# A change to a kernel

A Trainium2 kernel in raw Bass. Each change is traced through the code before it is run; then its result is given, and at the end why.

## The inputs

The reference program's inputs, by name, type and shape:

~~~text
L0_attn_x: float32 [4, 512, 128]
L0_attn_W_in: float32 [128, 128]
L0_attn_b_in: float32 [128]
L0_attn_log_A: float32 [128]
L0_attn_B_vec: float32 [128]
L0_attn_C: float32 [128, 128]
L0_attn_D: float32 [128]
L0_ffn_w_gate: float32 [352, 128]
L0_ffn_w_up: float32 [352, 128]
L0_ffn_w_down: float32 [128, 352]
L1_attn_Wq: float32 [128, 1024]
L1_attn_Wk: float32 [128, 1024]
L1_attn_Wv: float32 [128, 1024]
L1_attn_pre_proj: float32 [16, 16]
L1_attn_post_proj: float32 [16, 16]
L1_attn_mem_k: float32 [16, 16, 64]
L1_attn_mem_v: float32 [16, 16, 64]
L1_attn_Wo: float32 [1024, 128]
L1_attn_bo: float32 [128]
L1_ffn_w12: float32 [8, 256, 128]
L1_ffn_w3: float32 [8, 128, 128]
L1_ffn_shared_w1: float32 [512, 128]
L1_ffn_shared_w2: float32 [512, 128]
L1_ffn_shared_w3: float32 [128, 512]
L1_ffn_router_w: float32 [8, 128]
L1_ffn_expert_bias: float32 [8]
~~~

## The kernel

This version passes the check below. Parts that the changes do not touch are left out, as marked.

~~~python
import concourse.bass as bass
from concourse import mybir
from contextlib import ExitStack
F32 = mybir.dt.float32
I32 = mybir.dt.int32
BF16 = mybir.dt.bfloat16
ALU = mybir.AluOpType
ACT = mybir.ActivationFunctionType
AX = mybir.AxisListType
P = 128
B, T, D = 4, 512, 128
TT = T // P
FI, QB = 352, 16
FCH = [(0, 128), (128, 128), (256, 96)]
H, DH, MEM, TOPK = 16, 64, 16, 64
C = H * DH // P
NE, RH, SH = 8, 128, 4
UNITS = NE + SH
W = MEM + T
NT = [MEM + P * (t + 1) for t in range(TT)]
OFF = [sum(NT[:t]) for t in range(TT)]
STOT = sum(NT)
HEADS = B * H
TURNS = [(t, jt) for jt in range(TT) for t in range(jt, TT)]
DOWN = 2.0 ** -64
HIDDEN = -2.0 ** -4
LOW = -3e38
REST = 0x7FFFFFFF
WIN = 8
AIM = TOPK - 0.5
GAIN = 0.7
BELOW = -16.0
SAMPLE = (48, 128)
EPS = 1e-5
def mix_jobs():
    return iter(range(10))
def unit(i):
    return divmod(i, UNITS)
def mixed_layers_kernel(nc, xT, W_in, b_in, log_A, B_vec, Cm, Dv, w_gate, w_up, w_down, WqT, WkT, WvT,
                        pre, post, memkT, memvT, Wo, bo, w12T, w3T, s1T, s2T, s3T, rwT, ebias, steer, outT):
    ctx = ExitStack()
    with ctx:
        def sb(name, shape, dt=F32):
            return ctx.enter_context(nc.sbuf_tensor(name, shape, dt))
        def pb(name, cols):
            return ctx.enter_context(nc.psum_tensor(name, [P, cols], F32))
        names = {}
        def sem(name):
            if name not in names:
                names[name] = ctx.enter_context(nc.semaphore(name))
            return names[name]
        ident = sb("ident", [P, P])
# ... lines 53 to 56 left out
        earlier = sb("earlier", [P, NE, NE])
# ... lines 58 to 68 left out
        wq_s = sb("wq_s", [P, C, D])
        wk_s = sb("wk_s", [P, C, D])
        wv_s = sb("wv_s", [P, C, D])
        wo_s = sb("wo_s", [P, C, D])
        pre_s = sb("pre_s", [P, C, H])
        post_s = sb("post_s", [P, C, H])
        mk_s = sb("mk_s", [P, C, MEM])
        mv_s = sb("mv_s", [P, C, MEM])
        mixed = sb("mixed", [P, C, 4, D])
        AT = sb("AT", [P, H, D])
        G = sb("G", [P, H, MEM])
        Bw = sb("Bw", [P, H, D])
        Um = sb("Um", [P, 2, D])
        w12_s = sb("w12_s", [P, NE, 2 * RH])
        w3_s = sb("w3_s", [P, NE, D])
# ... lines 84 to 99 left out
        Y = [sb(f"Y{i}", [P, W]) for i in range(2)]
        U_st = [turned[:, 3 + i, :].rearrange("p (t d) -> p t d", t=TT) for i in range(2)]
        PT = turned[:, 0:3, :].rearrange("p i n -> p (i n)")[:, 0:P * len(TURNS)]
# ... lines 103 to 106 left out
        h_tok = [x[:, :, :].rearrange("p t n -> p (t n)")[:, 0:TT * FI].rearrange("p (t f) -> p t f", t=TT) for x in Sx + Ex]
        work = sb("work", [P, TT, W])
        qe = work[:, :, :].rearrange("p t n -> p (t n)")[:, 0:TT * FI]
        mixed_flat = mixed[:, :, :, :].rearrange("p c k d -> p (c k d)")
        def tiles_of(flat):
            return [flat[:, OFF[t]:OFF[t] + NT[t]] for t in range(TT)]
        y = [tiles_of(mixed_flat[:, STOT * i:STOT * i + STOT]) for i in range(2)]
# ... lines 114 to 124 left out
        away = sb("away", [P, TT])
        away2 = sb("away2", [P, TT])
        flips = sb("flips", [P, TT], I32)
# ... lines 128 to 141 left out
        RT = B * TT
# ... lines 143 to 154 left out
        bE = pb("bE", 512)
        bFGI = pb("bFGI", 1536)
        bF, bG, bI = (bFGI[:, 512 * i:512 * i + 512] for i in range(3))
        bH = pb("bH", 512)
# ... lines 159 to 161 left out
        octo = quad + [bE[:, :], bF, bG, bH[:, :]]
        block = ctx.enter_context(nc.Block())
        mm = nc.tensor.matmul
        loads = {
# ... lines 166 to 168 left out
                      for i, w in enumerate((w_gate, w_up))]
                     + [(wg_raw[0:96, i, 2, :], w[256:352, :]) for i, w in enumerate((w_gate, w_up))]
                     + [(wd_raw[:, :], w_down)],
            "w_qk": [(wq_s[:, :, :], WqT), (wk_s[:, :, :], WkT), (mk_s[:, :, :], memkT)]
                    + [(pre_s[64 * i:64 * i + 64, :, :], pre[i:i + 1, :, :].rearrange("a c k -> a (c k)")
                        .broadcast_to((64, C * H)).rearrange("p (c k) -> p c k", c=C)) for i in range(2)],
            "w_vo": [(wv_s[:, :, :], WvT), (wo_s[:, :, :], Wo), (mv_s[:, :, :], memvT)]
                    + [(post_s[64 * i:64 * i + 64, :, :], post[i:i + 1, :, :].rearrange("a c k -> a (c k)")
                        .broadcast_to((64, C * H)).rearrange("p (c k) -> p c k", c=C)) for i in range(2)],
            "w_moe": [(w12_s[:, :, :], w12T), (w3_s[:, :, :], w3T), (s1_s[:, :], s1T), (s2_s[:, :], s2T),
                      (s3_s[:, :, :], s3T), (rw_s[:, :], rwT), (eb_s[:, :], ebias.broadcast_to((P, NE)))],
        }
        LOADED = {k: 16 * len(v) for k, v in loads.items()}
        @block.sync
        def _(sp):
            for b in range(B):
                sp.dma_start(xr[:, b, :], xT[b, :, :]).then_inc(sem(f"x_loaded{b}"), 16)
            for key in ("w_small", "w_qk", "w_fp4", "w_vo", "w_moe"):
                for dst, src in loads[key]:
                    sp.dma_start(dst, src).then_inc(sem(key), 16)
            for b in range(B):
                sp.wait_ge(sem("out_ready"), b + 1)
                sp.dma_start(outT[b, :, :], xc[:, b, :]).then_inc(sem("stored"), 16)
            sp.wait_ge(sem("stored"), 16 * B)
        @block.tensor
        def _(pe):
            jobs = mix_jobs()
            def mix(k=1):
                for _ in range(k):
                    j = next(jobs)
                    pe.wait_ge(sem("mix_ready"), C * j + 1)
                    if j:
                        pe.wait_ge(sem("mix_copied"), j)
                    for i in range(1 if j < 9 else 2):
                        for c in range(C):
                            pe.wait_ge(sem("mix_ready"), C * j + c + 1)
                            if j < 8:
                                last = mm(bH[:, :], (wk_s if j < 4 else wv_s)[:, c, :], mixed[:, c, :, :], start=c == 0, stop=c == C - 1)
                            elif j == 8:
                                last = mm(bH[:, 0:H * MEM], wq_s[:, c, :], mixed[:, c, 0:2, :], start=c == 0, stop=c == C - 1)
                            else:
                                last = mm(bH[:, i * P:i * P + P], mixed[:, c, i, :], wo_s[:, c, :], start=c == 0, stop=c == C - 1)
                            if j < 9:
                                last.then_inc(sem("mix_used"), 1)
                    pe.drain().then_inc(sem("mix_done"), 1)
            def means(q, sequences):
                for b in sequences:
                    if q == 0:
                        pe.wait_ge(sem(f"x_loaded{b}"), 16)
                    elif q < 3:
                        pe.wait_ge(sem("res_ready"), B * (q - 1) + b + 1)
                    else:
                        pe.wait_ge(sem("sum_taken"), b + 1)
                    mm(quad[b], mean_w[:, :], xr[:, b, :], start=True, stop=True).then_inc(sem("ln_mean"), 1)
            def deviations(q):
                for b in range(B):
                    pe.wait_ge(sem("ln_sq"), B * q + b + 1)
                    for t in range(TT):
                        last = mm(quad[b][:, t:t + 1], sq[:, b, t * P:t * P + P], mean_w[:, 0:1], start=True, stop=True)
                    last.then_inc(sem("ln_var"), 1)
                for b in range(B):
                    pe.wait_ge(sem("ln_diag"), B * q + b + 1)
                    mm(quad[b], ones_w[:, :], diag[:, b, :], start=True, stop=True).then_inc(sem("ln_wide"), 1)
            pe.wait_ge(sem("const_ready"), 1)
            means(0, range(B))
            deviations(0)
            pe.wait_ge(sem("w_small"), LOADED["w_small"])
            for b in range(B):
                pe.wait_ge(sem("ln_out"), b + 1)
                mm(quad[b], win_s[:, :], xn[:, b, :], start=True, stop=True).then_inc(sem("u_done"), 1)
            mix(3)
            for b in range(B):
                pe.wait_ge(sem("scan_done"), b + 1)
                if b == 3:
                    pe.wait_ge(sem("res_ready"), 1)
                mm(octo[4 + b % 3], c_s[:, :], xc[:, b, :], start=True, stop=True).then_inc(sem("y_ssm"), 1)
            pe.wait_ge(sem("wq4_ready"), 1)
            pe.wait_ge(sem("ident_ready"), 1)
# ... lines 247 to 257 left out
                for t in range(TT):
                    last = nc.tensor.transpose(quad[b][:, t * P:t * P + P], xn[:, b, t * P:t * P + P], ident[:, :])
                last.then_inc(sem("xt_done"), 1)
            mix(1)
            for b in range(B):
                pe.wait_ge(sem("xq_ready"), b + 1)
                if b == 3:
                    pe.wait_ge(sem("xqT_copied"), 1)
                for t in range(TT):
                    last = nc.tensor.transpose(octo[4 + b % 3][:, t * P:t * P + P], xc[:, b, t * P:t * P + P], ident[:, :])
                last.then_inc(sem("xqT_done"), 1)
                if b < 2:
                    mix(1)
            def gate_up(b):
                pe.wait_ge(sem("xqT_copied"), b + 1)
                for t in range(TT):
                    i = TT * b + t
                    if i >= 2:
                        pe.wait_ge(sem("h_tok_done"), i - 1)
                    mm(quad[i % 2][:, 0:FI], sq[:, b, t * P:t * P + P], guT[:, 0, :], start=True, stop=True)
                    mm(quad[2 + i % 2][:, 0:FI], sq[:, b, t * P:t * P + P], guT[:, 1, :], start=True, stop=True).then_inc(sem("gu_done"), 1)
            gate_up(0)
            mix(1)
            for b in range(B):
                if b < B - 1:
                    gate_up(b + 1)
                    mix(1)
                pe.wait_ge(sem("hq_ready"), b + 1)
                for k, (o, n) in enumerate(FCH):
                    if b and k == 0:
# ... lines 288 to 296 left out
                last.then_inc(sem("down_done"), 1)
            means(2, (B - 1,))
            deviations(2)
            pe.wait_ge(sem("mix_copied"), 10)
            def keys(g):
                b, h = divmod(g, H)
                if g >= 4:
                    pe.wait_ge(sem("u_copied"), g - 3)
                elif g:
                    pe.wait_ge(sem("y_copied"), g)
                mm(bE[:, :], AT[:, h, :], xn[:, b, :], start=True, stop=True).then_inc(sem("y_done"), 1)
            def projected(g):
                b, h = divmod(g, H)
                pe.wait_ge(sem("y_copied"), min(g + 4, HEADS))
                for jt in range(TT):
                    done = mm(bE[:, jt * P:jt * P + P], xn[:, b, jt * P:jt * P + P], Bw[:, h, :], start=True, stop=True)
                done.then_inc(sem("projected"), 1)
            def scores(g):
# ... lines 315 to 320 left out
                for t in range(TT):
# ... lines 322 to 326 left out
                    else:
                        mm(scores_in[3][:, 0:MEM], x_t, k[:, 0:MEM], start=True, stop=True).then_inc(sem("s_done"), 1)
                        last = mm(scores_in[3][:, MEM:W], x_t, k[:, MEM:W], start=True, stop=True)
                    if t in (1, 3):
                        last.then_inc(sem("s_done"), 1)
            def turn_weights(g):
                pe.wait_ge(sem("spread_ready"), g + 1)
                for k, (t, jt) in enumerate(TURNS):
                    a = MEM + jt * P
                    last = mm(bFGI[:, k * P:k * P + P], Ex[g % 2][:, t, a:a + P], spread[:, t, :], start=True, stop=True)
                last.then_inc(sem("turned_all"), 1)
# ... lines 338 to 350 left out
            def found(g):
                pe.wait_ge(sem("pick_ready"), g + 1)
                mm(hits_in, ones_w[:, 0:1], pick[:, :, :], start=True, stop=True).then_inc(sem("hits_ready"), 1)
            def memory_values(b):
                pe.wait_ge(sem("mem_ready"), H * (b + 1))
                for i in range(2):
                    for t in range(TT):
                        last = nc.tensor.transpose(bFGI[:, i * T + t * P:i * T + t * P + P], mem_w[:, t, 8 * i:8 * i + 8, :], ident[:, :])
                last.then_inc(sem("memT_done"), 1)
                pe.wait_ge(sem("memT_copied"), b + 1)
                for i in range(2):
                    last = mm(bH[:, :], Um[:, i, :], memT[:, i, :], start=False, stop=i == 1)
                last.then_inc(sem("att_done"), 1)
# ... lines 364 to 389 left out
            def up(i):
# ... lines 391 to 401 left out
                mm(quad[i % 2], w1, xn[:, b, :], start=True, stop=True)
                mm(quad[2 + i % 2], w2, xn[:, b, :], start=True, stop=True).then_inc(sem("mo_up"), 1)
                if u == SH - 2:
                    pe.wait_ge(sem("gates_ready"), b + 1)
# ... lines 406 to 420 left out
        @block.scalar
        def _(act):
            cp = ACT.Copy
            jobs = mix_jobs()
            def mix_copy(k=1):
                for _ in range(k):
                    j = next(jobs)
                    act.wait_ge(sem("mix_done"), j + 1)
                    four = bH[:, :].rearrange("p (h d) -> p h d", h=4)
                    if j < 4:
                        last = nc.scalar.activation(AT[:, 4 * j:4 * j + 4, :], four, cp, scale=float(DH) ** -0.5)
                    elif j < 8:
                        last = nc.scalar.activation(Bw[:, 4 * j - 16:4 * j - 12, :], four, cp)
                    elif j == 8:
                        last = nc.scalar.activation(G[:, :, :], bH[:, 0:H * MEM].rearrange("p (h m) -> p h m", h=H), cp, scale=float(DH) ** -0.5)
                    else:
                        last = nc.scalar.activation(Um[:, :, :], bH[:, 0:2 * P].rearrange("p (i d) -> p i d", i=2), cp)
                    last.then_inc(sem("mix_copied"), 1)
            def squares(q, sequences):
                for b in sequences:
                    act.wait_ge(sem("ln_xc"), B * q + b + 1)
                    nc.scalar.activation(sq[:, b, :], xc[:, b, :], ACT.Square).then_inc(sem("ln_sq"), 1)
            def diagonals(q):
                for b in range(B):
                    act.wait_ge(sem("ln_inv"), B * q + b + 1)
                    nc.scalar.activation(rstd[:, TT * b:TT * b + TT], rstd[:, TT * b:TT * b + TT], ACT.Sqrt)
                    act.drain()
                    for t in range(TT):
                        last = nc.scalar.activation(diag[:, b, t * P:t * P + P], ident[:, :], cp, scale=rstd[:, TT * b + t:TT * b + t + 1])
                    last.then_inc(sem("ln_diag"), 1)
            act.wait_ge(sem("ident_ready"), 1)
            squares(0, range(B))
            diagonals(0)
            act.wait_ge(sem("w_small"), LOADED["w_small"])
            nc.scalar.activation(negA[:, :], vecs[:, 1:2], ACT.Exp).then_inc(sem("expA"), 1)
            act.wait_ge(sem("bB_ready"), 1)
            for b in range(B):
                act.wait_ge(sem("u_done"), b + 1)
                nc.scalar.activation(sq[:, b, :], quad[b], ACT.Identity, scale=vecs[:, 2:3], bias=bB[:, :]).then_inc(sem("scan_in_ready"), 1)
            mix_copy(3)
            act.wait_ge(sem("w4_turned"), 1)
            for i in range(2):
                nc.scalar.activation(guT[:, i, :], quad[i][:, 0:FI], cp)
# ... lines 464 to 468 left out
            for b in range(B):
                act.wait_ge(sem("xt_done"), b + 1)
                nc.scalar.activation(xc[:, b, :], quad[b], cp).then_inc(sem("x_tok_ready"), 1)
            mix_copy(1)
            for b in range(B):
                act.wait_ge(sem("xqT_done"), b + 1)
                nc.scalar.activation(sq[:, b, :], octo[4 + b % 3], cp).then_inc(sem("xqT_copied"), 1)
                if b < 2:
                    mix_copy(1)
            def silus(b):
                for i in range(TT * b, TT * b + TT):
                    act.wait_ge(sem("gu_done"), i + 1)
                    nc.scalar.activation(hsilu[:, i % 2, :], quad[i % 2][:, 0:FI], ACT.Silu).then_inc(sem("hsilu_ready"), 1)
            silus(0)
            mix_copy(1)
            for b in range(B):
                if b < B - 1:
                    silus(b + 1)
                    mix_copy(1)
                for k, (o, n) in enumerate(FCH):
                    act.wait_ge(sem("hqT_done"), 3 * b + k + 1)
                    nc.scalar.activation(hqT[0:n, b % 2, k, :], octo[4 + k][0:n, :], cp).then_inc(sem("hqT_copied"), 1)
            squares(2, range(B))
            diagonals(2)
            def key_copy(g):
                act.wait_ge(sem("y_done"), g + 1)
                if g >= 2:
                    act.wait_ge(sem("s_done"), 3 * (g - 1))
                nc.scalar.activation(Y[g % 2][:, MEM:W], bE[:, :], cp).then_inc(sem("y_copied"), 1)
            def first_tally(g):
                act.wait_ge(sem("fetched"), TT * (g + 1))
                act.wait_ge(sem("thr0_ready"), g + 1)
                for t in range(2, TT):
                    last = nc.scalar.activation(unread[1][:, OFF[t]:OFF[t] + NT[t]], Sx[g % 2][:, t, 0:NT[t]], ACT.Sign, bias=cf[g % 2][:, 0, t:t + 1],
                                                accum_out=above[:, t:t + 1])
                last.then_inc(sem("tallied0_last"), 1)
            def tally(g):
                act.wait_ge(sem("nthr1_ready"), g + 1)
                for t in range(TT):
                    last = nc.scalar.activation(unread[0][:, OFF[t]:OFF[t] + NT[t]], Sx[g % 2][:, t, 0:NT[t]], ACT.Sign, bias=nthr[g % 2][0][:, t:t + 1],
                                                accum_out=signs[:, t:t + 1])
                last.then_inc(sem("tallied"), 1)
            def count(g):
                act.wait_ge(sem("nthr2_ready"), g + 1)
                for t in range(TT):
                    last = nc.scalar.activation(unread[2][:, OFF[t]:OFF[t] + NT[t]], Sx[g % 2][:, t, 0:NT[t]], ACT.Sign, bias=nthr[g % 2][1][:, t:t + 1],
                                                accum_out=over[g % 2][:, t:t + 1])
                last.then_inc(sem("counted"), 1)
            def weigh(g):
                if g >= 2:
                    act.wait_ge(sem("turned_all"), g - 1)
                    act.wait_ge(sem("mem_ready"), g - 1)
                act.wait_ge(sem("nmax_ready"), g + 1)
                for t in range(TT):
                    nc.scalar.activation(Ex[g % 2][:, t, 0:NT[t]], Sx[g % 2][:, t, 0:NT[t]], ACT.Exp,
                                         bias=nmax[g % 2][:, t:t + 1], scale=1 / DOWN).then_inc(sem("exp_done"), 1)
            def turned_copy(g):
                act.wait_ge(sem("turned_all"), g + 1)
                if g:
                    act.wait_ge(sem("pv_done"), g)
                nc.scalar.activation(PT, bFGI[:, 0:P * len(TURNS)], cp).then_inc(sem("pt_copied"), 1)
            def value_copy(g):
                act.wait_ge(sem("projected"), g + 1)
                if g >= 2:
                    act.wait_ge(sem("pv_done"), g - 1)
                nc.scalar.activation(U_st[g % 2], bE[:, :].rearrange("p (t d) -> p t d", t=TT), cp).then_inc(sem("u_copied"), 1)
            def memory_copies(b):
                act.wait_ge(sem("memT_done"), b + 1)
                nc.scalar.activation(memT, bFGI[:, 0:2 * T].rearrange("p (i n) -> p i n", i=2), cp).then_inc(sem("memT_copied"), 1)
# ... lines 538 to 570 left out
        def _(dve):
            V = nc.vector
# ... lines 573 to 600 left out
            def centre(q, sequences):
                for b in sequences:
                    dve.wait_ge(sem("ln_mean"), B * q + b + 1)
                    V.tensor_tensor(xc[:, b, :], xr[:, b, :], quad[b], ALU.subtract).then_inc(sem("ln_xc"), 1)
            def scale(q):
                for b in range(B):
                    r = rstd[:, TT * b:TT * b + TT]
                    dve.wait_ge(sem("ln_var"), B * q + b + 1)
                    V.tensor_scalar(r, quad[b][:, 0:TT], EPS, None, ALU.add)
                    dve.drain()
                    V.reciprocal(r, r).then_inc(sem("ln_inv"), 1)
                for b in range(B):
                    dve.wait_ge(sem("ln_wide"), B * q + b + 1)
                    V.tensor_tensor(xn[:, b, :], xc[:, b, :], quad[b], ALU.mult).then_inc(sem("ln_out"), 1)
            centre(0, range(B))
            scale(0)
            dve.wait_ge(sem("w_small"), LOADED["w_small"])
# ... lines 618 to 627 left out
            dve.wait_ge(sem("w_fp4"), LOADED["w_fp4"])
# ... lines 629 to 643 left out
            def down_add(b):
                dve.wait_ge(sem("down_done"), b + 1)
                V.tensor_tensor(xr[:, b, :], xr[:, b, :], bE[:, :], ALU.add).then_inc(sem("res_ready"), 1)
# ... lines 647 to 659 left out
            dve.wait_ge(sem("w_moe"), LOADED["w_moe"])
            dve.wait_ge(sem("masks_ready"), 1)
            def free_for_fetch(g):
                if g >= 2:
                    dve.wait_ge(sem("exp_done"), TT * (g - 1))
                    dve.wait_ge(sem("counted"), g - 1)
            def fetch(g, tiles):
                for t in tiles:
                    if t != 1:
                        dve.wait_ge(sem("s_done"), 3 * g + (1, 0, 2, 3)[t])
                    V.tensor_tensor_reduce(out=Sx[g % 2][:, t, 0:NT[t]], in0=scores_in[t], in1=causal[:, W - NT[t]:W], scale=DOWN, scalar=LOW,
                                           op0=ALU.add, op1=ALU.max, accum_out=rmax[g % 2][:, t:t + 1]).then_inc(sem("fetched"), 1)
            def measure_first(g):
                dve.wait_ge(sem("fetched"), TT * g + 1)
                V.tensor_reduce(size[g % 2][:, 0:1], Sx[g % 2][:, 0, MEM:MEM + SAMPLE[0]], AX.X, ALU.add, apply_absolute_value=True)
            def measure_others(g):
                dve.wait_ge(sem("fetched"), TT * g + 4)
                V.tensor_reduce(size[g % 2][:, 1:TT], Sx[g % 2][:, 1:TT, MEM:MEM + SAMPLE[1]], AX.X, ALU.add,
                                apply_absolute_value=True).then_inc(sem("sized"), 1)
            def tally(g):
                dve.wait_ge(sem("thr0_ready"), g + 1)
                for t in range(2):
                    last = V.tensor_scalar(unread[1][:, OFF[t]:OFF[t] + NT[t]], Sx[g % 2][:, t, 0:NT[t]], cf[g % 2][:, 0, t:t + 1], 0.0, ALU.is_ge, ALU.add,
                                           accum_out=above[:, t:t + 1])
                last.then_inc(sem("tallied0"), 1)
            def flip(g):
                dve.wait_ge(sem("counted"), g + 1)
                V.tensor_tensor(away[:, :], over[g % 2][:, :], steer_s[:, 5, :], ALU.add).then_inc(sem("away_ready"), 1)
                dve.wait_ge(sem("away_ready"), g + 1)
                V.tensor_scalar(flips[:, :], away[:, :].bitcast(I32), REST, None, ALU.bitwise_or).then_inc(sem("flips_ready"), 1)
                dve.wait_ge(sem("flips_ready"), g + 1)
                for t in (3, 2, 1, 0):
                    dve.wait_ge(sem("y_ready"), TT * g + 4 - t)
                    V.tensor_scalar(near[t].bitcast(I32), y[g % 2][t].bitcast(I32), flips[:, t:t + 1], None, ALU.bitwise_xor).then_inc(sem("flipped"), 1)
            def nearest(g, tiles):
                for t in tiles:
                    dve.wait_ge(sem("flipped"), TT * g + 4 - t)
                    last = V.max(top[:, t, :], near[t])
                last.then_inc(sem("topped"), 1)
            def read_hits(g):
                dve.wait_ge(sem("hits_ready"), g + 1)
                with nc.allow_low_precision(reason="whole numbers up to 512"):
                    V.tensor_reduce(hits[:, TT:TT + 1], hits_in[:, :, 0:WIN], AX.XY, ALU.add).then_inc(sem("hits_added"), 1)
                    V.tensor_reduce(hits[:, 0:TT], hits_in, AX.X, ALU.add).then_inc(sem("hits_read"), 1)
# ... lines 704 to 736 left out
            def keep(g):
                for t in range(TT):
                    dve.wait_ge(sem("exp_done"), TT * g + t + 1)
                    V.scalar_tensor_tensor(Ex[g % 2][:, t, 0:NT[t]], y[g % 2][t], yk[:, t:t + 1], Ex[g % 2][:, t, 0:NT[t]],
                                           ALU.is_ge, ALU.mult, accum_out=rsum[:, t:t + 1]).then_inc(sem("kept"), 1)
                dve.wait_ge(sem("kept"), TT * (g + 1))
                V.reciprocal(rinv[g % 2][:, :], rsum[:, :]).then_inc(sem("p_ready"), 1)
            def take_sum(b):
                dve.wait_ge(sem("att_done"), b + 1)
                V.scalar_tensor_tensor(xr[:, b, :], bH[:, :], vecs[:, 4:5], xr[:, b, :], ALU.add, ALU.add).then_inc(sem("sum_taken"), 1)
            def pick_tops(g):
                dve.wait_ge(sem("topped"), 2 * g + 2)
                V.tensor_tensor(picked_top[:, :, :], pick[:, :, 0:WIN], top[:, :, :], ALU.mult).then_inc(sem("top_picked"), 1)
            def add_tops(g):
                dve.wait_ge(sem("top_picked"), g + 1)
                V.tensor_reduce(vk[:, :], picked_top[:, :, :], AX.X, ALU.add).then_inc(sem("vk_ready"), 1)
            def last_kept(g):
                dve.wait_ge(sem("vk_ready"), g + 1)
                V.tensor_tensor(yk[:, :].bitcast(I32), vk[:, :].bitcast(I32), flips[:, :], ALU.bitwise_xor).then_inc(sem("yk_ready"), 1)
# ... lines 756 to 808 left out
            def weigh_experts(b):
                rows = slice(TT * b, TT * b + TT)
                V.scalar_tensor_tensor(gate[:, :, :], rank[:, :, :], 2.0, score[:, rows, :], ALU.is_lt, ALU.mult)
                dve.drain()
                high, middle, low = (gates[:, rows, NE * i:NE * i + NE] for i in range(3))
                V.tensor_copy(high, gate[:, :, :])
                dve.drain()
                V.tensor_tensor(gate[:, :, :], gate[:, :, :], high, ALU.subtract)
                dve.drain()
                V.tensor_copy(middle, gate[:, :, :])
                dve.drain()
                V.tensor_tensor(low, gate[:, :, :], middle, ALU.subtract).then_inc(sem("gates_ready"), 1)
            dve.wait_ge(sem("score_ready"), 1)
            def add_out(b):
                dve.wait_ge(sem("mo_down"), UNITS * (b + 1))
                V.tensor_tensor(xc[:, b, :], xr[:, b, :], octo[6 + b % 2], ALU.add).then_inc(sem("out_ready"), 1)
            for i in range(B * UNITS):
                b, u = unit(i)
# ... lines 827 to 844 left out
        @block.gpsimd
        def _(pool):
            Gp = nc.gpsimd
            Gp.memset(ident[:, :], 0.0)
            Gp.memset(causal[:, :], 0.0)
            Gp.memset(earlier[:, :, :], 1.0)
            Gp.memset(onehot[:, :, :], 0.0)
# ... lines 852 to 861 left out
                pool.drain()
            Gp.tensor_copy(ident_h[:, :], ident[:, :])
            pool.drain().then_inc(sem("masks_ready"), 1)
            for j in mix_jobs():
                if j == 0:
                    for key in ("w_qk", "w_vo"):
                        pool.wait_ge(sem(key), LOADED[key])
                for c in range(C):
                    if j:
                        pool.wait_ge(sem("mix_used"), C * (j - 1) + c + 1)
                    if j < 8:
                        w, m = ((wq_s, pre_s), (wo_s, post_s))[j // 4]
                        heads = m[:, c, 4 * (j % 4):4 * (j % 4) + 4]
                        last = Gp.tensor_tensor(mixed[:, c, :, :], w[:, c, :].unsqueeze(1).broadcast_to((P, 4, D)),
                                         heads.unsqueeze(2).broadcast_to((P, 4, D)), ALU.mult)
                    else:
                        w, m = ((mk_s, pre_s), (mv_s, post_s))[j - 8]
                        last = Gp.tensor_tensor(mixed[:, c, 0:2, :].rearrange("p i (h m) -> p (i h) m", m=MEM), w[:, c, :].unsqueeze(1).broadcast_to((P, H, MEM)),
                                         m[:, c, :].unsqueeze(2).broadcast_to((P, H, MEM)), ALU.mult)
                    last.then_inc(sem("mix_ready"), 1)
            pool.wait_ge(sem("mix_copied"), 10)
            def stage_memory_keys(g):
                if g >= 2:
                    pool.wait_ge(sem("s_done"), 3 * (g - 1))
                Gp.tensor_copy(Y[g % 2][:, 0:MEM], G[:, g % H, :]).then_inc(sem("g_staged"), 1)
            def first_threshold(g):
                ph = g % 2
                pool.wait_ge(sem("sized"), g + 1)
                if g >= 2:
                    pool.wait_ge(sem("counted"), g - 1)
                Gp.tensor_tensor(cf[ph][:, :, :], size[ph][:, :].unsqueeze(1).broadcast_to((P, 5, TT)), steer_s[:, 0:5, :],
                                 ALU.mult).then_inc(sem("thr0_ready"), 1)
                Gp.tensor_scalar(nmax[ph][:, :], rmax[ph][:, :], -1 / DOWN, None, ALU.mult).then_inc(sem("nmax_ready"), 1)
            def second_threshold(g):
                ph = g % 2
                pool.wait_ge(sem("tallied0"), g + 1)
                pool.wait_ge(sem("tallied0_last"), g + 1)
                Gp.tensor_tensor(moved[:, :], above[:, :], cf[ph][:, 2, :], ALU.mult)
                pool.drain()
                Gp.tensor_tensor(nthr[ph][0][:, :], moved[:, :], cf[ph][:, 1, :], ALU.add).then_inc(sem("nthr1_ready"), 1)
                pool.drain()
                Gp.tensor_tensor(cf[ph][:, 4, :], nthr[ph][0][:, :], cf[ph][:, 4, :], ALU.add)
            def third_threshold(g):
                ph = g % 2
                pool.wait_ge(sem("tallied"), g + 1)
                Gp.tensor_tensor(moved[:, :], signs[:, :], cf[ph][:, 3, :], ALU.mult)
                pool.drain()
                Gp.tensor_tensor(nthr[ph][1][:, :], moved[:, :], cf[ph][:, 4, :], ALU.add)
                pool.drain().then_inc(sem("nthr2_ready"), 1)
            def shift(g):
                ph = g % 2
                if g >= 2:
                    pool.wait_ge(sem("kept"), TT * (g - 1))
                for t in (3, 2, 1, 0):
                    Gp.tensor_tensor(y[ph][t], Sx[ph][:, t, 0:NT[t]], nthr[ph][1][:, t:t + 1].broadcast_to((P, NT[t])), ALU.add).then_inc(sem("y_ready"), 1)
            def pick_last(g):
                pool.wait_ge(sem("away_ready"), g + 1)
                Gp.tensor_tensor(away2[:, :], away[:, :], away[:, :], ALU.mult)
                pool.drain()
                Gp.tensor_tensor(pick[:, :, :], odd2[:, :].unsqueeze(1).broadcast_to((P, TT, 2 * WIN)),
                                 away2[:, :].unsqueeze(2).broadcast_to((P, TT, 2 * WIN)), ALU.subtract)
                pool.drain()
                Gp.tensor_scalar(pick[:, :, :], pick[:, :, :], 0.0, None, ALU.is_equal).then_inc(sem("pick_ready"), 1)
            def spread_scale(g):
                b, h = divmod(g, H)
                r = rinv[g % 2]
                pool.wait_ge(sem("p_ready"), g + 1)
                if g:
                    pool.wait_ge(sem("turned_all"), g)
                Gp.tensor_tensor(spread[:, :, :], ident[:, :].unsqueeze(1).broadcast_to((P, TT, P)),
                                 r[:, :].unsqueeze(2).broadcast_to((P, TT, P)), ALU.mult).then_inc(sem("spread_ready"), 1)
                if h == 0 and b:
                    pool.wait_ge(sem("memT_done"), b)
                Gp.tensor_tensor(mem_w[:, :, h, :], Ex[g % 2][:, :, 0:MEM], r[:, :].unsqueeze(2).broadcast_to((P, TT, MEM)), ALU.mult).then_inc(sem("mem_ready"), 1)
# ... lines 936 to 977 left out
def kernel(**inputs):
# ... lines 979 to 982 left out
    def col(x):
        return x.reshape(-1, 1)
    def chunked(w):
        return w.reshape(-1, P, w.shape[1]).transpose(1, 0, 2)
    def by_half(w):
        return w.reshape(C, 2, H).transpose(1, 0, 2)
    def mem(m):
        return m.transpose(0, 2, 1).reshape(C, P, MEM).transpose(1, 0, 2)
    arrays = {
        "xT": a["L0_attn_x"].transpose(0, 2, 1), "W_in": a["L0_attn_W_in"], "b_in": col(a["L0_attn_b_in"]),
        "log_A": col(a["L0_attn_log_A"]), "B_vec": col(a["L0_attn_B_vec"]), "C": a["L0_attn_C"], "D": col(a["L0_attn_D"]),
        "w_gate": a["L0_ffn_w_gate"], "w_up": a["L0_ffn_w_up"], "w_down": a["L0_ffn_w_down"],
        "WqT": chunked(a["L1_attn_Wq"].T), "WkT": chunked(a["L1_attn_Wk"].T), "WvT": chunked(a["L1_attn_Wv"].T),
        "pre": by_half(a["L1_attn_pre_proj"]), "post": by_half(a["L1_attn_post_proj"].T),
        "memkT": mem(a["L1_attn_mem_k"]), "memvT": mem(a["L1_attn_mem_v"]), "Wo": chunked(a["L1_attn_Wo"]), "bo": col(a["L1_attn_bo"]),
        "w12T": a["L1_ffn_w12"].transpose(2, 0, 1), "w3T": a["L1_ffn_w3"].transpose(2, 0, 1),
        "s1T": a["L1_ffn_shared_w1"].T, "s2T": a["L1_ffn_shared_w2"].T, "s3T": chunked(a["L1_ffn_shared_w3"].T),
# ... lines 1000 to 1004 left out
    for name, v in arrays.items():
        v = np.ascontiguousarray(v)
        feeds[f"in_{name}"] = v
        args.append(nc.dram_tensor(f"in_{name}", v.shape, mybir.dt.from_np(v.dtype), kind="ExternalInput").ap())
    args.append(nc.dram_tensor("outT", (B, D, T), F32, kind="ExternalOutput").ap())
# ... lines 1010 to 1013 left out
~~~

## The check

Each version is built for the chip and then run in the instruction-level simulator with its race detector on. The run must end, and the outputs must be finite and agree with the reference within bounds. A version can fail by a data race, a semaphore race, a deadlock, NaN or inf, wrong values, a read of memory that it has not written, or a refusal by the build. The simulator fills memory that was never written with NaN and refuses most reads of bytes that still belong to an earlier tile.

## Change 1, to the kernel above

~~~diff
--- before.py
+++ after.py
@@ -14,6 +14,9 @@
 FCH = [(0, 128), (128, 128), (256, 96)]
 H, DH, MEM, TOPK = 16, 64, 16, 64
 C = H * DH // P
+HD = D + MEM
+PART = P // H
+PAIRS = P // PART * HD
 NE, RH, SH = 8, 128, 4
 UNITS = NE + SH
 W = MEM + T
@@ -26,6 +29,7 @@
 HIDDEN = -2.0 ** -4
 LOW = -3e38
 REST = 0x7FFFFFFF
+TWO = 0x40000000
 WIN = 8
 AIM = TOPK - 0.5
 GAIN = 0.7
@@ -33,7 +37,10 @@
 SAMPLE = (48, 128)
 EPS = 1e-5
 def mix_jobs():
-    return iter(range(10))
+    for i in range(2):
+        for lo in range(0, PAIRS, 512):
+            yield i, lo, min(PAIRS, lo + 512)
+    yield 2, 0, 2 * D
 def unit(i):
     return divmod(i, UNITS)
 def mixed_layers_kernel(nc, xT, W_in, b_in, log_A, B_vec, Cm, Dv, w_gate, w_up, w_down, WqT, WkT, WvT,
@@ -70,14 +77,17 @@
         wk_s = sb("wk_s", [P, C, D])
         wv_s = sb("wv_s", [P, C, D])
         wo_s = sb("wo_s", [P, C, D])
-        pre_s = sb("pre_s", [P, C, H])
-        post_s = sb("post_s", [P, C, H])
+        spread_heads = [sb(f"spread_heads{i}", [P, P]) for i in range(2)]
         mk_s = sb("mk_s", [P, C, MEM])
         mv_s = sb("mv_s", [P, C, MEM])
-        mixed = sb("mixed", [P, C, 4, D])
-        AT = sb("AT", [P, H, D])
-        G = sb("G", [P, H, MEM])
-        Bw = sb("Bw", [P, H, D])
+        mixed = sb("mixed", [P, 2 * PAIRS])
+        turned_heads = [mixed[:, PAIRS * i:PAIRS * i + PAIRS] for i in range(2)]
+        per_head = [sb(f"per_head{i}", [P, H, HD]) for i in range(2)]
+        AT, G = per_head[0][:, :, 0:D], per_head[0][:, :, D:HD]
+        Bw, UmT = per_head[1][:, :, 0:D], per_head[1][:, :, D:HD]
+        um_turned = sb("um_turned", [P, H, MEM])
+        heads_store = [nc.dram_tensor(f"heads_store{i}", [P, H * HD], F32, kind="Internal").ap() for i in range(2)]
+        mixed_store = [nc.dram_tensor(f"mixed_store{i}", [P, PAIRS], F32, kind="Internal").ap() for i in range(2)]
         Um = sb("Um", [P, 2, D])
         w12_s = sb("w12_s", [P, NE, 2 * RH])
         w3_s = sb("w3_s", [P, NE, D])
@@ -107,7 +117,7 @@
         h_tok = [x[:, :, :].rearrange("p t n -> p (t n)")[:, 0:TT * FI].rearrange("p (t f) -> p t f", t=TT) for x in Sx + Ex]
         work = sb("work", [P, TT, W])
         qe = work[:, :, :].rearrange("p t n -> p (t n)")[:, 0:TT * FI]
-        mixed_flat = mixed[:, :, :, :].rearrange("p c k d -> p (c k d)")
+        mixed_flat = mixed[:, :]
         def tiles_of(flat):
             return [flat[:, OFF[t]:OFF[t] + NT[t]] for t in range(TT)]
         y = [tiles_of(mixed_flat[:, STOT * i:STOT * i + STOT]) for i in range(2)]
@@ -169,12 +179,9 @@
                       for i, w in enumerate((w_gate, w_up))]
                      + [(wg_raw[0:96, i, 2, :], w[256:352, :]) for i, w in enumerate((w_gate, w_up))]
                      + [(wd_raw[:, :], w_down)],
-            "w_qk": [(wq_s[:, :, :], WqT), (wk_s[:, :, :], WkT), (mk_s[:, :, :], memkT)]
-                    + [(pre_s[64 * i:64 * i + 64, :, :], pre[i:i + 1, :, :].rearrange("a c k -> a (c k)")
-                        .broadcast_to((64, C * H)).rearrange("p (c k) -> p c k", c=C)) for i in range(2)],
-            "w_vo": [(wv_s[:, :, :], WvT), (wo_s[:, :, :], Wo), (mv_s[:, :, :], memvT)]
-                    + [(post_s[64 * i:64 * i + 64, :, :], post[i:i + 1, :, :].rearrange("a c k -> a (c k)")
-                        .broadcast_to((64, C * H)).rearrange("p (c k) -> p c k", c=C)) for i in range(2)],
+            "w_qk": [(wq_s[:, :, :], WqT), (wk_s[:, :, :], WkT), (mk_s[:, :, :], memkT)],
+            "w_vo": [(wv_s[:, :, :], WvT), (wo_s[:, :, :], Wo), (mv_s[:, :, :], memvT)],
+            "w_mix": [(spread_heads[i][H * k:H * k + H, H * k:H * k + H], w) for i, w in enumerate((pre, post)) for k in range(PART)],
             "w_moe": [(w12_s[:, :, :], w12T), (w3_s[:, :, :], w3T), (s1_s[:, :], s1T), (s2_s[:, :], s2T),
                       (s3_s[:, :, :], s3T), (rw_s[:, :], rwT), (eb_s[:, :], ebias.broadcast_to((P, NE)))],
         }
@@ -183,34 +190,66 @@
         def _(sp):
             for b in range(B):
                 sp.dma_start(xr[:, b, :], xT[b, :, :]).then_inc(sem(f"x_loaded{b}"), 16)
-            for key in ("w_small", "w_qk", "w_fp4", "w_vo", "w_moe"):
+            for key in ("w_small", "w_qk", "w_fp4", "w_vo", "w_mix", "w_moe"):
+                if key == "w_mix":
+                    sp.wait_ge(sem("heads_zeroed"), 1)
                 for dst, src in loads[key]:
                     sp.dma_start(dst, src).then_inc(sem(key), 16)
+            for i in range(2):
+                sp.wait_ge(sem("heads_copied"), 6 * i + 6)
+                sp.dma_start(heads_store[i], per_head[i][:, :, :].rearrange("p h n -> p (h n)")).then_inc(sem(f"heads_stored{i}"), 16)
+            for i in range(2):
+                sp.wait_ge(sem(f"heads_stored{i}"), 16)
+                for k in range(PART):
+                    rows = slice(H * k, H * k + H)
+                    sp.dma_start(turned_heads[i][rows, :].rearrange("p (s n) -> p s n", n=HD),
+                                 heads_store[i][rows, :].rearrange("s (h n) -> h s n", n=HD)).then_inc(sem(f"heads_turned{i}"), 16)
+            for i in range(2):
+                sp.wait_ge(sem("mix_copied"), 5 * i + 5)
+                sp.dma_start(mixed_store[i], turned_heads[i]).then_inc(sem(f"mix_stored{i}"), 16)
+                sp.wait_ge(sem(f"mix_stored{i}"), 16)
+                for k in range(PART):
+                    rows = slice(H * k, H * k + H)
+                    sp.dma_start(per_head[i][rows, :, :], mixed_store[i][rows, :].rearrange("h (s n) -> s h n", n=HD)).then_inc(sem(f"mix_back{i}"), 16)
             for b in range(B):
                 sp.wait_ge(sem("out_ready"), b + 1)
                 sp.dma_start(outT[b, :, :], xc[:, b, :]).then_inc(sem("stored"), 16)
             sp.wait_ge(sem("stored"), 16 * B)
         @block.tensor
         def _(pe):
-            jobs = mix_jobs()
+            jobs = enumerate(mix_jobs())
+            def head_products(i):
+                pe.wait_ge(sem(("w_qk", "w_vo")[i]), LOADED[("w_qk", "w_vo")[i]])
+                left, right, kept = ((wk_s, wq_s, mk_s), (wv_s, wo_s, mv_s))[i]
+                for k in range(2):
+                    if i:
+                        pe.wait_ge(sem("heads_copied"), 6 if k == 0 else 2 * k + 2)
+                    for j in range(4):
+                        for half in range(2):
+                            rows = slice(DH * half, DH * half + DH)
+                            last = mm(octo[4 + 2 * half + k][:, j * D:j * D + D], left[rows, 4 * k + j, :], right[rows, 4 * k + j, :], start=True, stop=True)
+                            if j == 3:
+                                last.then_inc(sem(f"heads_done{half}"), 1)
+                pe.wait_ge(sem("heads_copied"), 6 * i + 2)
+                for c in range(C):
+                    for half in range(2):
+                        rows = slice(DH * half, DH * half + DH)
+                        last = mm(octo[4 + 2 * half][:, c * MEM:c * MEM + MEM], right[rows, c, :], kept[rows, c, :], start=True, stop=True)
+                        if c == C - 1:
+                            last.then_inc(sem(f"heads_done{half}"), 1)
             def mix(k=1):
                 for _ in range(k):
-                    j = next(jobs)
-                    pe.wait_ge(sem("mix_ready"), C * j + 1)
-                    if j:
-                        pe.wait_ge(sem("mix_copied"), j)
-                    for i in range(1 if j < 9 else 2):
-                        for c in range(C):
-                            pe.wait_ge(sem("mix_ready"), C * j + c + 1)
-                            if j < 8:
-                                last = mm(bH[:, :], (wk_s if j < 4 else wv_s)[:, c, :], mixed[:, c, :, :], start=c == 0, stop=c == C - 1)
-                            elif j == 8:
-                                last = mm(bH[:, 0:H * MEM], wq_s[:, c, :], mixed[:, c, 0:2, :], start=c == 0, stop=c == C - 1)
-                            else:
-                                last = mm(bH[:, i * P:i * P + P], mixed[:, c, i, :], wo_s[:, c, :], start=c == 0, stop=c == C - 1)
-                            if j < 9:
-                                last.then_inc(sem("mix_used"), 1)
-                    pe.drain().then_inc(sem("mix_done"), 1)
+                    j, (i, lo, hi) = next(jobs)
+                    pe.wait_ge(sem("mix_copied" if j else "w_mix"), j if j else LOADED["w_mix"])
+                    if i == 2:
+                        pe.wait_ge(sem("um_gathered"), 1)
+                        for a in range(2):
+                            last = nc.tensor.transpose(bH[:, a * P:a * P + P], um_turned[:, 8 * a:8 * a + 8, :], ident[:, :])
+                    else:
+                        if lo == 0:
+                            pe.wait_ge(sem(f"heads_turned{i}"), 16 * PART)
+                        last = mm(bH[:, 0:hi - lo], spread_heads[i][:, :], turned_heads[i][:, lo:hi], start=True, stop=True)
+                    last.then_inc(sem("mix_done"), 1)
             def means(q, sequences):
                 for b in sequences:
                     if q == 0:
@@ -236,7 +275,9 @@
             for b in range(B):
                 pe.wait_ge(sem("ln_out"), b + 1)
                 mm(quad[b], win_s[:, :], xn[:, b, :], start=True, stop=True).then_inc(sem("u_done"), 1)
-            mix(3)
+            head_products(0)
+            head_products(1)
+            pe.wait_ge(sem("heads_copied"), 12)
             for b in range(B):
                 pe.wait_ge(sem("scan_done"), b + 1)
                 if b == 3:
@@ -258,7 +299,7 @@
                 for t in range(TT):
                     last = nc.tensor.transpose(quad[b][:, t * P:t * P + P], xn[:, b, t * P:t * P + P], ident[:, :])
                 last.then_inc(sem("xt_done"), 1)
-            mix(1)
+            mix(2)
             for b in range(B):
                 pe.wait_ge(sem("xq_ready"), b + 1)
                 if b == 3:
@@ -267,7 +308,7 @@
                     last = nc.tensor.transpose(octo[4 + b % 3][:, t * P:t * P + P], xc[:, b, t * P:t * P + P], ident[:, :])
                 last.then_inc(sem("xqT_done"), 1)
                 if b < 2:
-                    mix(1)
+                    mix(2 - b)
             def gate_up(b):
                 pe.wait_ge(sem("xqT_copied"), b + 1)
                 for t in range(TT):
@@ -281,7 +322,8 @@
             for b in range(B):
                 if b < B - 1:
                     gate_up(b + 1)
-                    mix(1)
+                if b < 2:
+                    mix(2)
                 pe.wait_ge(sem("hq_ready"), b + 1)
                 for k, (o, n) in enumerate(FCH):
                     if b and k == 0:
@@ -297,7 +339,9 @@
                 last.then_inc(sem("down_done"), 1)
             means(2, (B - 1,))
             deviations(2)
-            pe.wait_ge(sem("mix_copied"), 10)
+            mix(1)
+            pe.wait_ge(sem("mix_copied"), 11)
+            pe.wait_ge(sem("mix_back0"), 16 * PART)
             def keys(g):
                 b, h = divmod(g, H)
                 if g >= 4:
@@ -421,18 +465,23 @@
         @block.scalar
         def _(act):
             cp = ACT.Copy
-            jobs = mix_jobs()
+            jobs = enumerate(mix_jobs())
+            def head_copies(i):
+                for k in range(2):
+                    for half in range(2):
+                        act.wait_ge(sem(f"heads_done{half}"), 3 * i + k + 1)
+                        nc.scalar.activation(per_head[i][:, 8 * k + half:8 * k + 8:2, 0:D], octo[4 + 2 * half + k].rearrange("p (h d) -> p h d", h=4), cp).then_inc(sem("heads_copied"), 1)
+                for half in range(2):
+                    act.wait_ge(sem(f"heads_done{half}"), 3 * i + 3)
+                    nc.scalar.activation(per_head[i][:, half:H:2, D:HD], octo[4 + 2 * half][:, 0:C * MEM].rearrange("p (h m) -> p h m", h=C), cp).then_inc(sem("heads_copied"), 1)
             def mix_copy(k=1):
                 for _ in range(k):
-                    j = next(jobs)
+                    j, (i, lo, hi) = next(jobs)
                     act.wait_ge(sem("mix_done"), j + 1)
-                    four = bH[:, :].rearrange("p (h d) -> p h d", h=4)
-                    if j < 4:
-                        last = nc.scalar.activation(AT[:, 4 * j:4 * j + 4, :], four, cp, scale=float(DH) ** -0.5)
-                    elif j < 8:
-                        last = nc.scalar.activation(Bw[:, 4 * j - 16:4 * j - 12, :], four, cp)
-                    elif j == 8:
-                        last = nc.scalar.activation(G[:, :, :], bH[:, 0:H * MEM].rearrange("p (h m) -> p h m", h=H), cp, scale=float(DH) ** -0.5)
+                    if i == 0:
+                        last = nc.scalar.activation(turned_heads[0][:, lo:hi], bH[:, 0:hi - lo], cp, scale=float(DH) ** -0.5)
+                    elif i == 1:
+                        last = nc.scalar.activation(turned_heads[1][:, lo:hi], bH[:, 0:hi - lo], cp)
                     else:
                         last = nc.scalar.activation(Um[:, :, :], bH[:, 0:2 * P].rearrange("p (i d) -> p i d", i=2), cp)
                     last.then_inc(sem("mix_copied"), 1)
@@ -457,7 +506,8 @@
             for b in range(B):
                 act.wait_ge(sem("u_done"), b + 1)
                 nc.scalar.activation(sq[:, b, :], quad[b], ACT.Identity, scale=vecs[:, 2:3], bias=bB[:, :]).then_inc(sem("scan_in_ready"), 1)
-            mix_copy(3)
+            head_copies(0)
+            head_copies(1)
             act.wait_ge(sem("w4_turned"), 1)
             for i in range(2):
                 nc.scalar.activation(guT[:, i, :], quad[i][:, 0:FI], cp)
@@ -469,12 +519,12 @@
             for b in range(B):
                 act.wait_ge(sem("xt_done"), b + 1)
                 nc.scalar.activation(xc[:, b, :], quad[b], cp).then_inc(sem("x_tok_ready"), 1)
-            mix_copy(1)
+            mix_copy(2)
             for b in range(B):
                 act.wait_ge(sem("xqT_done"), b + 1)
                 nc.scalar.activation(sq[:, b, :], octo[4 + b % 3], cp).then_inc(sem("xqT_copied"), 1)
                 if b < 2:
-                    mix_copy(1)
+                    mix_copy(2 - b)
             def silus(b):
                 for i in range(TT * b, TT * b + TT):
                     act.wait_ge(sem("gu_done"), i + 1)
@@ -484,12 +534,14 @@
             for b in range(B):
                 if b < B - 1:
                     silus(b + 1)
-                    mix_copy(1)
+                if b < 2:
+                    mix_copy(2)
                 for k, (o, n) in enumerate(FCH):
                     act.wait_ge(sem("hqT_done"), 3 * b + k + 1)
                     nc.scalar.activation(hqT[0:n, b % 2, k, :], octo[4 + k][0:n, :], cp).then_inc(sem("hqT_copied"), 1)
             squares(2, range(B))
             diagonals(2)
+            mix_copy(1)
             def key_copy(g):
                 act.wait_ge(sem("y_done"), g + 1)
                 if g >= 2:
@@ -686,7 +738,7 @@
                 dve.wait_ge(sem("counted"), g + 1)
                 V.tensor_tensor(away[:, :], over[g % 2][:, :], steer_s[:, 5, :], ALU.add).then_inc(sem("away_ready"), 1)
                 dve.wait_ge(sem("away_ready"), g + 1)
-                V.tensor_scalar(flips[:, :], away[:, :].bitcast(I32), REST, None, ALU.bitwise_or).then_inc(sem("flips_ready"), 1)
+                V.tensor_scalar(flips[:, :], away[:, :].bitcast(I32), REST, TWO, ALU.bitwise_or, ALU.bitwise_xor).then_inc(sem("flips_ready"), 1)
                 dve.wait_ge(sem("flips_ready"), g + 1)
                 for t in (3, 2, 1, 0):
                     dve.wait_ge(sem("y_ready"), TT * g + 4 - t)
@@ -845,6 +897,9 @@
         @block.gpsimd
         def _(pool):
             Gp = nc.gpsimd
+            for w in spread_heads:
+                last = Gp.memset(w[:, :], 0.0)
+            last.then_inc(sem("heads_zeroed"), 1)
             Gp.memset(ident[:, :], 0.0)
             Gp.memset(causal[:, :], 0.0)
             Gp.memset(earlier[:, :, :], 1.0)
@@ -862,24 +917,9 @@
                 pool.drain()
             Gp.tensor_copy(ident_h[:, :], ident[:, :])
             pool.drain().then_inc(sem("masks_ready"), 1)
-            for j in mix_jobs():
-                if j == 0:
-                    for key in ("w_qk", "w_vo"):
-                        pool.wait_ge(sem(key), LOADED[key])
-                for c in range(C):
-                    if j:
-                        pool.wait_ge(sem("mix_used"), C * (j - 1) + c + 1)
-                    if j < 8:
-                        w, m = ((wq_s, pre_s), (wo_s, post_s))[j // 4]
-                        heads = m[:, c, 4 * (j % 4):4 * (j % 4) + 4]
-                        last = Gp.tensor_tensor(mixed[:, c, :, :], w[:, c, :].unsqueeze(1).broadcast_to((P, 4, D)),
-                                         heads.unsqueeze(2).broadcast_to((P, 4, D)), ALU.mult)
-                    else:
-                        w, m = ((mk_s, pre_s), (mv_s, post_s))[j - 8]
-                        last = Gp.tensor_tensor(mixed[:, c, 0:2, :].rearrange("p i (h m) -> p (i h) m", m=MEM), w[:, c, :].unsqueeze(1).broadcast_to((P, H, MEM)),
-                                         m[:, c, :].unsqueeze(2).broadcast_to((P, H, MEM)), ALU.mult)
-                    last.then_inc(sem("mix_ready"), 1)
-            pool.wait_ge(sem("mix_copied"), 10)
+            for i in range(2):
+                pool.wait_ge(sem(f"mix_back{i}"), 16 * PART)
+            Gp.tensor_copy(um_turned[:, :, :], UmT).then_inc(sem("um_gathered"), 1)
             def stage_memory_keys(g):
                 if g >= 2:
                     pool.wait_ge(sem("s_done"), 3 * (g - 1))
@@ -984,8 +1024,6 @@
         return x.reshape(-1, 1)
     def chunked(w):
         return w.reshape(-1, P, w.shape[1]).transpose(1, 0, 2)
-    def by_half(w):
-        return w.reshape(C, 2, H).transpose(1, 0, 2)
     def mem(m):
         return m.transpose(0, 2, 1).reshape(C, P, MEM).transpose(1, 0, 2)
     arrays = {
@@ -993,7 +1031,7 @@
         "log_A": col(a["L0_attn_log_A"]), "B_vec": col(a["L0_attn_B_vec"]), "C": a["L0_attn_C"], "D": col(a["L0_attn_D"]),
         "w_gate": a["L0_ffn_w_gate"], "w_up": a["L0_ffn_w_up"], "w_down": a["L0_ffn_w_down"],
         "WqT": chunked(a["L1_attn_Wq"].T), "WkT": chunked(a["L1_attn_Wk"].T), "WvT": chunked(a["L1_attn_Wv"].T),
-        "pre": by_half(a["L1_attn_pre_proj"]), "post": by_half(a["L1_attn_post_proj"].T),
+        "pre": a["L1_attn_pre_proj"], "post": a["L1_attn_post_proj"].T,
         "memkT": mem(a["L1_attn_mem_k"]), "memvT": mem(a["L1_attn_mem_v"]), "Wo": chunked(a["L1_attn_Wo"]), "bo": col(a["L1_attn_bo"]),
         "w12T": a["L1_ffn_w12"].transpose(2, 0, 1), "w3T": a["L1_ffn_w3"].transpose(2, 0, 1),
         "s1T": a["L1_ffn_shared_w1"].T, "s2T": a["L1_ffn_shared_w2"].T, "s3T": chunked(a["L1_ffn_shared_w3"].T),
~~~

### Trace

1. Hunks in order.
- Constants: HD=144, PART=8, PAIRS=16·144=2304, TWO.
- `mix_jobs`: five column pieces per i (four of 512, one of 256), then job (2,0,256): 11 jobs.
- Buffers: `spread_heads` [128,128]×2, `mixed` [128,4608], `per_head` [128,16,144]×2 holding AT, G, Bw, UmT; `um_turned`; four DRAM stores.
- `mixed_flat` is now `mixed[:, :]`.
- Loads: `w_mix`, 16 DMAs, LOADED=256; pre_s and post_s go.
- SP: `heads_zeroed` wait, two round trips through DRAM.
- PE: `head_products`, new `mix`, call sites, final waits.
- ACT: `head_copies`, new `mix_copy`, call sites.
- DVE: `flips` gains an xor with TWO.
- Pool: two memsets, mixing loop removed, `um_turned` copy.
- Host: pre and post no longer split.

2. Banks. octo[4..7] = bE, bF, bG, bH. `octo[4 + 2 * half + k]` gives k=0: bE, bG; k=1: bF, bH. The MEM part uses bE, bG. Halves use rows 0:64 and 64:128, two row tiles. The Trainium skill, PSUM — Partial Sum Buffer, warns that different row tiles must not write one bank at once. Within one k the halves go to different banks, and bE, bF only ever get half 0, bG, bH only half 1. Every matmul has start=True, stop=True on its own columns, so cleared bits lose no sum.

3. `heads_copied` order per i: k0h0 (bE) 1, k0h1 (bG) 2, k1h0 (bF) 3, k1h1 (bH) 4, mem h0 (bE) 5, mem h1 (bG) 6; i=1 gives 7..12.
- i=0 MEM writes wait 2: bE and bG read. ACT then reads bF, bH only.
- i=1, k=0 waits 6; k=1 waits 4, already implied; MEM waits 8.
- `heads_done{half}` counts 3 per i; ACT waits 3i+k+1 and 3i+3: 1,2,3 then 4,5,6. The increment sits on j==3 of that half, the last writer of that bank.
- `wait_ge(heads_copied, 12)` precedes `y_ssm` writes into octo[4..6] and the first mix into bH. All four banks are ordered.

4. Head index. Chunk c holds heads 2c, 2c+1. c=4k+j gives head 8k+2j+half, and the slice `8k+half:8k+8:2` lists those four. MEM: `half:H:2` gives 2c+half. Old AT[dk,h,dq] = Σ wk·wq·pre; new out = left.T@right = [dk,dq] per head. G: right=wq, kept=mk gives [dq,m]. Bw: [dv,do]. UmT: wo.T@mv gives [do,m]. AT, G and Bw fit the old layouts. Old pre_s at head 2c+half held pre[2c+half,:], and the block lhsT is pre[h,h'], so out[h'] = Σ pre[h,h']·x[h]. post uses the same .T. The scale DH^-0.5 covers all of i=0, AT and G, as before.

5. Round trip. heads_store[p,(h n)]; for block k, rows s=16k..16k+15 are read "s (h n) -> h s n" into partition 16k+h, columns (s n), 16·144=2304. The way back reads "h (s n) -> s h n" into partition 16k+s. The SBUF side takes partitions from dim 0 only; the permutation is on the DRAM side with 576-byte runs. Each read waits `heads_stored{i}` or `mix_stored{i}` at 16, each with one DMA. `heads_turned{i}` and `mix_back{i}` are waited at the full 128. The overwrite of per_head[i] by mix_back follows SP's wait on `heads_stored{i}`, so the store has finished reading.

6. Mix counts. PE: 2, then 2+1, then 1, then 2+2, then 1 = 11. ACT: the same at the same places. Job j waits `mix_copied` j, freeing bH. The in-place write of turned_heads[i][:, lo:hi] waits `mix_done` j+1, carried by the matmul that read it. SP waits 5 and 10, matching jobs 0..4 and 5..9. Job 10 waits `um_gathered`, which needs `mix_back1`, which needs `mix_copied` 10, reached inside the b loop. `heads_turned0` needs `heads_copied` 12 on SP, reached early. No cycle forms. Job 10 transposes [128 do, 8·16] into [(h m), do], the old Um layout, and `wait_ge(mix_copied, 11)` covers Um and later bH use.

7. Removed waits. `keys` reads AT after `mix_back0`. `projected` reads Bw without a direct `mix_back1` wait, but PE waited `um_gathered`, raised after Pool saw both at 128. Pool's `shift` writes `y` inside `mixed` (STOT=144+272+400+528=1344, 2688 ≤ 4608): Pool waited `mix_back{i}`, issued after `mix_stored{i}`, so the store has read turned_heads. G for `stage_memory_keys` is covered by the same wait. Other aliases of `mixed` in lines 114 to 124 are left out.

8. `heads_zeroed`. Two Pool memsets write different tensors, spread_heads[0] then spread_heads[1], and only `last` carries the increment. SP waits 1, then DMAs into 16-partition blocks of both. Is the first memset complete? The Trainium skill, GPSIMD Engine Reference, says an instruction completes when all eight cores have drained their writes, and each core starts the next instruction after finishing its share of the previous one, on the same 16 partitions. Completion of the second therefore comes after each core's share of the first. The page does not state outright that the first one's writes have landed; this link is the thinnest in the change. PE reads spread_heads after `w_mix` 256, the full count.

9. `flips`. Old: away|0x7FFFFFFF is 0x7FFFFFFF or 0xFFFFFFFF. New: xor 0x40000000 gives 0x3FFFFFFF or 0xBFFFFFFF. Both ops are bitwise with raw immediates. `near = y ^ flips`. With away ≥ 0, positive y has bits below 0x40000000 whenever y<2, so near is positive and decreasing in y; negative y stay negative. With away<0 the signs swap, and the negative y nearest zero is largest. Scores are scaled by DOWN=2^-64 and HIDDEN is -2^-4, so |y|<2 and bit 30 is clear. The order is kept and the values lie below 2, where the old form gave huge ones. `last_kept` xors with the same flips, an exact inverse. `pick·top` with one-hot pick adds zeros exactly. Use of these values in `redo_missed` is left out.

10. Space. Old: pre_s, post_s 1024 B, mixed 16384, AT 8192, G 1024, Bw 8192 = 34816. New: 1024+18432+18432+1024 = 38912. Growth is 4096 B per partition; the total cannot be formed from the printed lines.

11. Weighing. Counts, banks, layouts and aliases close on printed lines. Open items, in the order met: SBUF growth of 4 KiB at build, the single increment over two memsets before the `w_mix` DMAs, and unseen aliases of `mixed`. The riskiest new access is the DMA into spread_heads[0], closed by `sp.wait_ge(sem("heads_zeroed"), 1)` together with per-core order on Pool. The version is expected to pass.

Verdict before the run: it passes the check (chance of passing: 66 in 100).

### Result

The version passed the check. It also gave the right result on a Trainium2 chip.

## Why change 1 passed

A near version failed with a data race:

~~~text
PsumBankConflict: PSUM bank conflict (core 0): PE WRITE(bE) and the earlier PE WRITE(bE) both use PSUM bank 3, partitions 0-31, and nothing orders them: the earlier instruction is PE instruction #29 and engine PE is only synchronized with PE instructions through #24. PSUM collision: two Tensor Engine matmuls from different row tiles (stationary operands at SBUF partitions 0 and 64, tiling mode 64x128) write the same PSUM bank quadrant (partitions 0-127 and 0-127) without ordering. The PE array runs different row tiles of one tiling mode concurrently; on trn2 this is NRT error 1004 (PSUM_COLLISION) at 4 or more fp32 columns per matmul and silently wrong sums at 1-2 columns.
[cut]
~~~

From that version to this one (the hunks that bear on the fault; 4 others are left out):

~~~diff
--- before.py
+++ after.py
@@ -221,18 +222,20 @@
                 pe.wait_ge(sem(("w_qk", "w_vo")[i]), LOADED[("w_qk", "w_vo")[i]])
                 left, right, kept = ((wk_s, wq_s, mk_s), (wv_s, wo_s, mv_s))[i]
-                for k in range(4):
+                for k in range(2):
                     if i:
-                        pe.wait_ge(sem("heads_copied"), k + 1 if k else 5)
+                        pe.wait_ge(sem("heads_copied"), 6 if k == 0 else 2 * k + 2)
                     for j in range(4):
-                        c, half = divmod(4 * k + j, 2)
+                        for half in range(2):
+                            rows = slice(DH * half, DH * half + DH)
+                            last = mm(octo[4 + 2 * half + k][:, j * D:j * D + D], left[rows, 4 * k + j, :], right[rows, 4 * k + j, :], start=True, stop=True)
+                            if j == 3:
+                                last.then_inc(sem(f"heads_done{half}"), 1)
+                pe.wait_ge(sem("heads_copied"), 6 * i + 2)
+                for c in range(C):
+                    for half in range(2):
                         rows = slice(DH * half, DH * half + DH)
-                        last = mm(octo[4 + k][:, j * D:j * D + D], left[rows, c, :], right[rows, c, :], start=True, stop=True)
-                    last.then_inc(sem("heads_done"), 1)
-                pe.wait_ge(sem("heads_copied"), 5 * i + 1)
-                for h in range(H):
-                    c, half = divmod(h, 2)
-                    rows = slice(DH * half, DH * half + DH)
-                    last = mm(octo[4][:, h * MEM:h * MEM + MEM], right[rows, c, :], kept[rows, c, :], start=True, stop=True)
-                last.then_inc(sem("heads_done"), 1)
+                        last = mm(octo[4 + 2 * half][:, c * MEM:c * MEM + MEM], right[rows, c, :], kept[rows, c, :], start=True, stop=True)
+                        if c == C - 1:
+                            last.then_inc(sem(f"heads_done{half}"), 1)
             def mix(k=1):
                 for _ in range(k):
@@ -465,9 +468,11 @@
             jobs = enumerate(mix_jobs())
             def head_copies(i):
-                for k in range(4):
-                    act.wait_ge(sem("heads_done"), 5 * i + k + 1)
-                    nc.scalar.activation(per_head[i][:, 4 * k:4 * k + 4, 0:D], octo[4 + k].rearrange("p (h d) -> p h d", h=4), cp).then_inc(sem("heads_copied"), 1)
-                act.wait_ge(sem("heads_done"), 5 * i + 5)
-                nc.scalar.activation(per_head[i][:, :, D:HD], octo[4][:, 0:H * MEM].rearrange("p (h m) -> p h m", h=H), cp).then_inc(sem("heads_copied"), 1)
+                for k in range(2):
+                    for half in range(2):
+                        act.wait_ge(sem(f"heads_done{half}"), 3 * i + k + 1)
+                        nc.scalar.activation(per_head[i][:, 8 * k + half:8 * k + 8:2, 0:D], octo[4 + 2 * half + k].rearrange("p (h d) -> p h d", h=4), cp).then_inc(sem("heads_copied"), 1)
+                for half in range(2):
+                    act.wait_ge(sem(f"heads_done{half}"), 3 * i + 3)
+                    nc.scalar.activation(per_head[i][:, half:H:2, D:HD], octo[4 + 2 * half][:, 0:C * MEM].rearrange("p (h m) -> p h m", h=C), cp).then_inc(sem("heads_copied"), 1)
             def mix_copy(k=1):
                 for _ in range(k):
~~~

The most fragile place is `head_products`. Its matmuls take `rows = slice(DH * half, DH * half + DH)`, so operands start at SBUF partition 0 or 64, which are two row tiles. The deciding rule is in the Trainium skill, PSUM — Partial Sum Buffer: different row tiles must not write one bank at the same time, and software has to keep them apart. The message states the same rule.

The index `octo[4 + 2 * half + k]`, and `octo[4 + 2 * half]` for the MEM part, gives half 0 only bE and bF, and half 1 only bG and bH. No bank receives both row tiles.

The near version used `c, half = divmod(4 * k + j, 2)` with output `octo[4 + k]`. For k=0, j=0 (half 0) and j=1 (half 1) both wrote bE with no wait between them. This matches the message: two PE writes to bE, stationary operands at partitions 0 and 64. Instructions #29 and its successor are likely such neighbours. Its MEM loop into `octo[4]` alternated halves the same way, but the run stopped before it.

`heads_done{half}` and `wait_ge(sem("heads_copied"), 6 * i + 2)` keep the first ACT reads of bE and bG after the k=0 writes and before the MEM writes; the wait on `heads_copied` 6 orders the i=1, k=0 writes after the MEM reads of i=0.

The trace in hindsight. Step 2 decided it: each bank of `head_products` receives one row tile only. The counts hold on recount: 11 jobs, `heads_copied` 1..12, STOT 1344, growth 38912 − 34816 = 4096.

The result settles the doubt over space and leaves the order of the two memsets unproved. The build found room for the growth. The race detector accepted the single `heads_zeroed` increment over two memsets, and the chip gave the right result, which is no proof of that order.

Step 7 (other aliases of `mixed`), step 9 (`redo_missed`, a name that no printed line shows, and the bound |y|<2, assumed from DOWN and HIDDEN) and step 10 (the total) rested on left-out lines.

To carry over. When a change adds matmuls whose operands start at different SBUF partitions, such as 0 and 64, list the PSUM bank that each one writes. Where different row tiles of one tiling mode would write the same PSUM bank quadrant, give each row tile its own bank, or put a wait or an explicit drain between the writes, because queue order and disjoint columns do not separate them.
